# A change to a kernel

A Trainium2 kernel in raw Bass. Each change is traced through the code before it is run; then its result is given, and at the end why.

## The inputs

From the reference program:

~~~python
kernel_name = 'mk_decoder_postln_d4_seqx_r8_480f0d'
~~~

The reference program's inputs, by name, type and shape:

~~~text
x: float32 [8, 256, 256]
ctx_2048: float32 [8, 64, 256]
mask_BxS2_bk0: bool [8, 64]
L0_attn_W_qkv: float32 [768, 256]
L0_attn_b_qkv: float32 [768]
L0_attn_W_out: float32 [256, 256]
L0_attn_b_out: float32 [256]
L0_xattn_Wq: float32 [256, 256]
L0_xattn_bq: float32 [256]
L0_xattn_Wkv: float32 [256, 512]
L0_xattn_bkv: float32 [512]
L0_xattn_Wp: float32 [256, 256]
L0_xattn_bp: float32 [256]
L0_ffn_w1: float32 [704, 256]
L0_ffn_w2: float32 [704, 256]
L0_ffn_w3: float32 [256, 704]
L1_attn_w_qkv: float32 [5120, 256]
L1_attn_w_o: float32 [256, 2048]
L1_attn_q_norm_w: float32 [128]
L1_attn_q_norm_b: float32 [128]
L1_attn_k_norm_w: float32 [128]
L1_attn_k_norm_b: float32 [128]
L1_xattn_wq: float32 [256, 256]
L1_xattn_bq: float32 [256]
L1_xattn_wkv: float32 [512, 256]
L1_xattn_bkv: float32 [512]
L1_xattn_wp: float32 [256, 256]
L1_xattn_bp: float32 [256]
L1_ffn_w1: float32 [1024, 256]
L1_ffn_g1: float32 [256]
L1_ffn_w2: float32 [1024, 256]
L1_ffn_g2: float32 [256]
L1_ffn_w3: float32 [256, 1024]
L1_ffn_g3: float32 [1024]
L2_attn_Wq: float32 [256, 256]
L2_attn_Wk: float32 [256, 256]
L2_attn_Wv: float32 [256, 256]
L2_attn_Wo: float32 [256, 256]
L2_attn_rms_w: float32 [256]
L2_xattn_Wq: float32 [256, 256]
L2_xattn_Wg: float32 [256, 256]
L2_xattn_bg: float32 [256]
L2_xattn_Wkv: float32 [512, 256]
L2_xattn_Wo: float32 [256, 256]
L2_ffn_gate_w: float32 [1024, 256]
L2_ffn_gate_b: float32 [1024]
L2_ffn_val_w: float32 [1024, 256]
L2_ffn_val_b: float32 [1024]
L2_ffn_out_w: float32 [256, 1024]
L2_ffn_out_b: float32 [256]
L3_attn_Wq: float32 [256, 4096]
L3_attn_Wk: float32 [256, 512]
L3_attn_Wv: float32 [256, 512]
L3_attn_Wo: float32 [4096, 256]
L3_attn_q_norm_w: float32 [128]
L3_attn_k_norm_w: float32 [128]
L3_ffn_w_gate: float32 [1024, 256]
L3_ffn_w_up: float32 [1024, 256]
L3_ffn_w_down: float32 [256, 1024]
~~~

## The kernel

This version passes the check below. Parts that the changes do not touch are left out, as marked.

~~~python
from contextlib import ExitStack
import numpy as np
import concourse.bass as bass
from concourse import mybir
P = 128
SEQS = 8
TOK = 256
TT = TOK // P
DM = 256
KC = DM // P
CTX = 64
HEADS = 16
DH = DM // HEADS
PAD = 32
PCH = HEADS * PAD // P
WIDE = 128
F704, F1024 = 704, 1024
# ... lines 18 to 30 left out
BLOBS = [
# ... lines 32 to 34 left out
    ("L0F", [("w1", (KC, F704)), ("w2", (KC, F704)), ("w3", (6, DM))]),
    ("L1A", [("wq", (KC, 2048)), ("wg", (KC, 2048)), ("wk", (KC, 512)), ("wv", (KC, 512)), ("wo", (16, DM)),
             ("gb", (4, WIDE)), ("gbs", (4, WIDE)), ("cs", (TT, 2, WIDE))]),
    ("L1X", [("wq", (KC, DM)), ("wp", (KC, DM)), ("wk", (KC, DM)), ("wv", (KC, DM)),
             ("bq", (KC,)), ("bk", (KC,)), ("bv", (DM,)), ("bp", (DM,)), ("hm", (HEADS // KC,)), ("um", (2,))]),
    ("L1F", [("w1", (KC, F1024)), ("w2", (KC, F1024)), ("w3", (8, DM)), ("g1", (DM,)), ("g2", (DM,)), ("g3", (F1024,))]),
    ("L2A", [("wqk", (KC, 512)), ("wv", (KC, DM)), ("wo", (PCH, DM)), ("rms", (PCH,)), ("cs", (TT, 2, DM)),
# ... lines 42 to 48 stand in the diff
    ("L3F", [("w1", (KC, F1024)), ("w2", (KC, F1024)), ("w3", (8, DM)), ("h128", (P,))]),
]
CONSTS = [("ident", (P,)), ("causal", (P,)), ("cT", (KC, SEQS, CTX))]
def columns(shape):
# ... lines 53 to 67 left out
class Counted:
    def __init__(self, eng, own):
        self.eng, self.own, self.count = eng, own, {}
    def __call__(self, ins, sem=None, free=False):
        sem = self.own if sem is None else sem
        ins.then_inc(sem, 1)
        self.count[id(sem)] = self.count.get(id(sem), 0) + 1
        if not free:
            self.eng.wait_ge(sem, self.count[id(sem)])
class Core:
    def __init__(self, nc, ctx):
# ... lines 79 to 95 left out
        self.R = self.sb("R", [P, TT, DM])
        self.On = self.sb("On", [P, TT, DM])
        self.oT = self.sb("oT", [P, KC, TOK])
        self.st = self.sb("st", [P, TT, 6])
# ... lines 100 to 103 left out
        self.loaded = [ctx.enter_context(nc.semaphore(f"loaded_{name}")) for name, _ in BLOBS]
    def sb(self, name, shape, dt=F32):
        return self.ctx.enter_context(self.nc.sbuf_tensor("s_" + name, shape, dt))
    def bank(self, n, dt=F32):
        b = self.ps[:, n, :]
        return b if dt is F32 else b.bitcast(dt)
class Sublayer:
    def __init__(self, core, n):
        self.core, self.nc = core, core.nc
# ... lines 113 to 116 left out
        self.loaded = core.loaded[n]
        (self.x_copied, self.xT_made, self.xT_ready, self.y_made, self.var_ready, self.rstd_ready,
         self.vec_step, self.on_ready, self.oT_made, self.oT_ready, self.y_read) = self.sem(
# ... lines 120 to 125 left out
    def sb(self, name, shape, dt=F32):
        return self.ctx.enter_context(self.nc.sbuf_tensor(f"{self.tag}_{name}", shape, dt))
    def sem(self, *names):
        new = [self.ctx.enter_context(self.nc.semaphore(f"{self.tag}_{name}")) for name in names]
        self.sems += new
        return new
# ... lines 132 to 144 left out
    def pe_turn_x(self, pe, bank=0, t=0):
# ... lines 146 to 152 left out
    def act_xT(self, a, bank=0, t=0):
        c = self.core
        a.wait_ge(self.xT_made, t + 1)
        a.copy(c.XT[:], c.bank(bank).rearrange("p (k t) -> p k t", k=KC)).then_inc(self.xT_ready, 1)
# ... lines 157 to 167 left out
    def pe_project_on(self, pe, w, bank=1, t=0, tiles=range(TT)):
# ... lines 169 to 175 left out
    def act_oT(self, a, turn_bank=2, t=0):
        c = self.core
        a.wait_ge(self.oT_made, t + 1)
        a.copy(c.oT[:], c.bank(turn_bank).rearrange("p (k t) -> p k t", k=KC)).then_inc(self.oT_ready, 1)
    def vec_norm(self, v, i, bank, bias=None, apart=False):
# ... lines 181 to 210 left out
    def vec_add_y(self, v, at, bank, bias, t=0):
# ... lines 212 to 255 left out
def causal_scores(pe, c, bank, q, k, K=slice(0, P)):
# ... lines 257 to 266 left out
def sublayer_l0_attn(core, n, prefetch):
# ... lines 268 to 286 left out
    with Sublayer(core, n) as S:
# ... lines 288 to 297 left out
        (xb_ready, side_made, side_act, side_vec, scores_made, max_ready, exp_ready, turned, first_ready, second_ready,
         o_made, o_ready) = S.sem("xb_ready", "side_made", "side_act", "side_vec", "scores_made", "max_ready", "exp_ready",
# ... lines 300 to 353 left out
        def vec_side(v, x):
# ... lines 355 to 373 left out
            else:
                e.wait_ge(xb_ready, i + 1)
                v(e.tensor_tensor(c.R[:], Xb[:], halves, ALU.add), side_vec)
                S.vec_norm_stats(v)
        with nc.Block() as block:
# ... lines 379 to 382 left out
            def _(pe):
# ... lines 384 to 422 left out
                pe.wait_ge(S.loaded, 16)
# ... lines 424 to 435 left out
            def _(a):
                def exps(p):
# ... lines 438 to 440 left out
                    for x in range(2):
                        for j in range(TT):
                            cols = slice(0, P) if j == 0 else slice(P, 3 * P)
# ... lines 444 to 446 left out
                def take_first(p):
# ... lines 448 to 450 left out
                    a.copy(prT[:, p // 2 % 2, 2 * (p % 2), :], c.bank(4)[:, 0:3 * P]).then_inc(first_ready, 1)
                def take_out(q):
                    a.wait_ge(o_made, q + 1)
                    a.copy(OT[:, q // 4 % 2, q % 4, :], c.bank(6)[:, 0:TOK]).then_inc(o_ready, 1)
                a.wait_ge(S.loaded, 16)
# ... lines 456 to 467 left out
            def _(eng):
# ... lines 469 to 479 left out
                eng.wait_ge(S.loaded, 16)
# ... lines 481 to 515 left out
def sublayer_l0_cross(core, n, prefetch):
# ... lines 517 to 545 left out
    with Sublayer(core, n) as S:
        w = S.w
        row = S.sb("row", [P, TT, DM])
        kx = c.oT
        tmp = S.sb("tmp", [P, TT, DM])
        am, inv = (S.sb(x, [P, 2 * HEADS]) for x in ("am", "inv"))
# ... lines 552 to 575 left out
        def parts(j):
# ... lines 577 to 626 left out
        def vec_side(v, x):
# ... lines 628 to 636 left out
            else:
                e.wait_ge(xb_ready, i + 1)
# ... lines 639 to 663 left out
        with nc.Block() as block:
            @block.sync
            def _(sp):
                prefetch(sp)
                for p in range(U):
# ... lines 669 to 671 left out
                    sp.dma_start_transpose(out=pT[:, p % 4].rearrange("p x (t q) -> p (x t) q", q=P), in_=flat(pf[:, p % 4])).then_inc(
                        turned[p % 4], 16)
            @block.tensor
            def _(pe):
# ... lines 676 to 699 left out
                pe.wait_ge(S.loaded, 16)
# ... lines 701 to 731 left out
            def _(a):
# ... lines 733 to 742 left out
                a.wait_ge(S.loaded, 16)
# ... lines 744 to 747 left out
                for f in range(KC):
                    a.wait_ge(v_scaled, f + 1)
                    a.activation(vT[:, f, :], vT[:, f, :], ACT.Identity, bias=c.magic[:, 0:1], scale=vsc[:, f, 2:3]).then_inc(v_round, 1)
                for t in range(KT):
                    a.wait_ge(k_turned, t + 1)
                    a.copy(kT[:, :, t * P:(t + 1) * P], rows_of(K_TURN_BANK[t])).then_inc(kT_ready, 1)
# ... lines 754 to 762 left out
            def _(eng):
# ... lines 764 to 781 left out
                eng.wait_ge(S.loaded, 16)
# ... lines 783 to 790 left out
                for f in range(KC):
                    eng.wait_ge(vT_ready, f + 1)
                    a_, s_, i_ = (vsc[:, f, x:x + 1] for x in range(3))
# ... lines 794 to 817 left out
            def _(g):
# ... lines 819 to 832 left out
                for s in SLOTS:
# ... lines 834 to 836 left out
                    if i and s % PAIRS == 3:
                        if i > 1:
                            g.wait_ge(side_vec, vec_through(("Y+", i - 2)))
                        g.tensor_tensor(Xb[:], c.X[:, i * TT:(i + 1) * TT, :], over(w["bp"], TT), ALU.add).then_inc(xb_ready, 1)
# ... lines 841 to 843 left out
def mean_abs(S, parts, count, tot, mean, junk):
    nc, c = S.nc, S.core
    M = len(parts)
    sums_ready, last_sum_ready, sums_made = S.sem("sums_ready", "last_sum_ready", "sums_made")
# ... lines 848 to 851 left out
    def scalar(a):
        a.wait_ge(S.loaded, 16)
        a.activation(junk, parts[-1], ACT.Abs, accum_out=tot[:, M - 1:M]).then_inc(last_sum_ready, 1)
    def vector(v):
        e = v.eng
        e.wait_ge(S.loaded, 16)
        for m, part in enumerate(parts[:-1]):
# ... lines 859 to 862 left out
def ternary_weights(S, parts, outs, scale, inv):
    c = S.core
    inv_ready, part_rounded = S.sem("inv_ready", "part_rounded")
    def scalar(a):
        a.wait_ge(inv_ready, 1)
        for m, part in enumerate(parts):
            if m:
                a.activation(part, part, ACT.Identity, bias=c.magic[:, 0:1], scale=inv[:, m:m + 1]).then_inc(part_rounded, 1)
# ... lines 871 to 873 left out
        for m, part in enumerate(parts):
# ... lines 875 to 881 left out
def flat(ap):
    return ap.rearrange("p a b -> p (a b)")
def sublayer_l0_ffn(core, n, prefetch):
    nc, c = core.nc, core
    FCH = 6
    rows = [P] * 5 + [F704 - 5 * P]
    NS = SEQS
    with Sublayer(core, n) as S:
        w = S.w
        tot, mean, inv = (S.sb(x, [P, 4]) for x in ("tot", "mean", "inv"))
        sg = S.sb("sg", [P, 2, TOK])
        hT = S.sb("hT", [P, 2, FCH, TOK])
        gates_made, sig_ready, h_ready = S.sem("gates_made", "sig_ready", "h_ready")
        parts = [flat(w["w1"]), flat(w["w2"]), flat(w["w3"])]
# ... lines 896 to 915 left out
        with nc.Block() as block:
            @block.tensor
            def _(pe):
# ... lines 919 to 930 left out
                def down(t):
                    pe.wait_ge(h_ready, FCH * (t + 1))
# ... lines 933 to 965 left out
            def _(eng):
# ... lines 967 to 971 left out
                def hidden(t, m):
# ... lines 973 to 1003 left out
def sublayer_ternary_ffn(core, n, prefetch, kind):
    nc, c = core.nc, core
    NH = F1024 // 512
    FCH = F1024 // P
    norms, biases, hadamard = kind == "L1F", kind == "L2F", kind == "L3F"
# ... lines 1009 to 1029 stand in the diff
        h = S.sb("h", [P, HB, F1024])
        gt = S.sb("gt", [P, 2, 512])
        hiT = S.sb("hiT", [P, 2, F1024], BF16)
        if norms:
            xs = S.sb("xs", [P, DM])
# ... lines 1035 to 1041 stand in the diff
        (sums_ready, sums_made, inv_ready, part_ready, w_ready, xi_ready, xi_turned, xiT_ready, gu_made, silu_ready, gu_used,
         hscale_ready, hround_ready, hiT_ready, y_tile, xscale_ready, xround_ready) = S.sem(
            "sums_ready", "sums_made", "inv_ready", "part_ready", "w_ready", "xi_ready", "xi_turned", "xiT_ready", "gu_made",
            "silu_ready", "gu_used", "hscale_ready", "hround_ready", "hiT_ready", "y_tile", "xscale_ready", "xround_ready")
        last_sums_ready, rows_done = S.sem("last_sums_ready", "rows_done")
        last_stage = kind == "L3F"
        if norms:
# ... lines 1049 to 1055 stand in the diff
        parts = [flat(w["w1"]), flat(w["w2"]), flat(w["w3"])]
        warm = S.sb("warm", [P, 1])
        nmagic = S.sb("nmagic", [P, 1])
        count = 1.0 / (F1024 * DM)
        def row(t):
            return c.X[:, TT + t, :]
        with nc.Block() as block:
            @block.sync
            def _(sp):
                prefetch(sp)
                for t in range(NT):
                    sp.wait_ge(hround_ready, t + 1)
                    if t >= 2:
                        sp.wait_ge(hiT_ready, t - 1)
                    sp.dma_start_transpose(out=hqT[:, t % 2, :].rearrange("p (c q) -> p c q", q=P), in_=hq[:, t % 2, :]).then_inc(
# ... lines 1071 to 1075 left out
                    for i in range(SEQS - 3, SEQS):
                        sp.wait_ge(rows_done, TT * (i + 1))
                        store(c, sp, i)
            @block.tensor
# ... lines 1080 to 1090 stand in the diff
                    pe.wait_ge(xiT_ready, t + 1)
# ... lines 1092 to 1102 stand in the diff
                    if t:
                        pe.wait_ge(hround_ready, t)
                    for ch in range(FCH):
                        last = pe.transpose(c.bank(5 + ch // 4)[:, (ch % 4) * P:(ch % 4 + 1) * P],
# ... lines 1107 to 1116 left out
                def down(t):
# ... lines 1118 to 1122 left out
                    project(pe, c.bank(7)[:, 0:DM], lambda k: hiT[:, t % 2, k * P:(k + 1) * P],
                            lambda k: Wb[2][:, k, :], FCH).then_inc(y_tile, 1)
# ... lines 1125 to 1127 left out
                for s in range(NT + LAG):
# ... lines 1129 to 1139 left out
                    if not hadamard and s < NT:
                        turn_inputs(s)
            @block.scalar
            def _(a):
                def square_input(t):
                    if t:
                        a.wait_ge(xsum_ready, t)
# ... lines 1147 to 1161 stand in the diff
                        a.wait_ge(xi_ready, t - 1)
                    for q in range(XQ):
                        x = qx[:, q, :] if norms else row(t)
                        last = a.activation(xq[:, t % 2, q, :], x, ACT.Copy, scale=rq[:, t, q:q + 1])
                    last.then_inc(xround_ready, 1)
                def round_hidden(t):
                    a.wait_ge(hscale_ready, t + 1)
                    if hadamard:
                        x = c.ps[:, 5:7, :].rearrange("p a b -> p (a b)")
                    else:
                        x = qh[:] if norms else h[:, t % HB, :]
# ... lines 1173 to 1178 stand in the diff
                        a.activation(parts[m], parts[m], ACT.Tanh, scale=inv[:, m:m + 1]).then_inc(part_ready, 1)
                    elif m == 1:
                        a.activation(parts[1], parts[1], ACT.Identity, bias=c.magic[:, 0:1], scale=inv[:, 1:2]).then_inc(part_ready, 1)
                    elif m == 2:
                        a.activation(parts[2], parts[2], ACT.Identity, bias=c.magic[:, 0:1], scale=inv[:, 2:3]).then_inc(part_ready, 1)
                        a.wait_ge(part_ready, 2)
                        a.activation(flat(Wb[2][:]), parts[2], ACT.Identity, bias=nmagic[:, 0:1]).then_inc(part_ready, 1)
                if norms:
                    square_input(0)
                a.wait_ge(S.loaded, 16)
# ... lines 1189 to 1194 stand in the diff
                    a.activation(lnm[:, 0:3], mean[:, 0:3], ACT.Ln, bias=c.ones[:, 0:1], scale=-1.0).then_inc(ln_ready, 1)
                    prepare(0)
                else:
                    a.activation(warm[:], c.ones[:, 0:1], ACT.Silu)
                for s in range(NT + 4):
                    if 1 <= s <= NT:
# ... lines 1201 to 1208 left out
                    if 3 <= s < NT + 3:
                        round_hidden(s - 3)
                    if hadamard and 2 <= s < NT + 2:
                        for x in range(2):
                            a.wait_ge(u_turned, 2 * (s - 2) + x + 1)
                            a.copy(flat(uT[:, 4 * x:4 * x + 4, :]), c.bank(5 + x)).then_inc(uT_ready, 1)
# ... lines 1215 to 1221 stand in the diff
                        t = s - 4
                        a.wait_ge(hq_turned[t % 2], 16 * (t // 2 + 1))
                        if t >= 2:
                            a.wait_ge(y_tile, t - 1)
                        a.copy(hiT[:, t % 2, :], hqT[:, t % 2, :]).then_inc(hiT_ready, 1)
                    if norms and 1 <= s <= NT:
                        a.wait_ge(gu_used, s * NH)
# ... lines 1229 to 1233 left out
            def _(eng):
                v = Counted(eng, S.vec_step)
                def input_mean(t):
                    eng.wait_ge(xsum_ready, t + 1)
                    v(eng.tensor_scalar(ms[:, t, 0:1], ss[:, t, 0:1], 1.0 / DM, 1e-8, ALU.mult, ALU.add), xmean_ready)
                def input_factor(t):
# ... lines 1240 to 1246 stand in the diff
                    elif m == 2:
                        eng.wait_ge(part_ready, 3)
                        v(eng.tensor_scalar(out, out, -1.0, 1.0, ALU.max, ALU.min), w_ready, free=True)
                    else:
                        if m == 0:
                            v(eng.tensor_scalar(part, part, inv[:, 0:1], MAGIC, ALU.mult, ALU.add))
# ... lines 1253 to 1256 left out
                def scale_input(t):
# ... lines 1258 to 1266 left out
                    else:
                        v(eng.tensor_reduce(am[:, t, 0:1], row(t), AX.X, ALU.max, apply_absolute_value=True))
                        v(eng.tensor_scalar(am2[:, t, 0:XQ], am[:, t, 0:XQ], least, 1.0 / levels, ALU.max, ALU.mult))
                    v(eng.reciprocal(rc[:, t, 0:XQ], am2[:, t, 0:XQ]), None if norms else xscale_ready, free=not norms)
                    if norms:
                        v(eng.tensor_scalar(rq[:, t, 0:XQ], rc[:, t, 0:XQ], rr[:, t, 0:1], levels, ALU.mult, ALU.mult), xscale_ready, free=True)
                    if t:
                        input_factor(t)
                def quantize_input(t):
                    eng.wait_ge(xround_ready, t + 1)
# ... lines 1277 to 1302 stand in the diff
                        a_, b_ = (y.rearrange("p (g two x) -> p g two x", two=2, x=s * P) for y in (src, dst))
                        v(eng.tensor_tensor(b_[:, :, 0, :], a_[:, :, 0, :], a_[:, :, 1, :], ALU.add), free=True)
                        v(eng.tensor_tensor(b_[:, :, 1, :], a_[:, :, 0, :], a_[:, :, 1, :], ALU.subtract),
                          u_ready if s == 4 else None)
                        src, dst = dst, src
# ... lines 1308 to 1310 left out
                def scale_and_add(s):
                    t, o = s - 2, s - LAG
                    hidden, output = 0 <= t < NT, 0 <= o < NT
                    if hidden:
                        x = h[:, t % HB, :]
                        a_, b_, r_ = (y[:, t, 2:3] for y in (am, am2, rc))
                        if norms:
                            if t:
                                eng.wait_ge(hround_ready, t)
                            v(eng.tensor_tensor(qh[:], x, w["g3"], ALU.mult))
                            x = qh[:]
                        elif hadamard:
                            eng.wait_ge(had_made, t + 1)
                            x = c.ps[:, 5:7, :].rearrange("p a b -> p (a b)")
                        v(eng.tensor_reduce(a_, x, AX.X, ALU.max, apply_absolute_value=True), free=output)
# ... lines 1326 to 1342 stand in the diff
                            v(eng.tensor_scalar(rq[:, t, 2:3], r_, rr[:, t, 1:2], levels, ALU.mult, ALU.mult), hscale_ready, free=True)
                        v(eng.tensor_tensor(f[:, t, 2:3], b_, wsc[:, 2:3], ALU.mult))
                    if output:
                        v(eng.bn_aggr(c.mv[:, k, :], c.st[:, k, :]))
# ... lines 1347 to 1356 left out
                eng.wait_ge(S.loaded, 16)
# ... lines 1358 to 1363 left out
                eng.wait_ge(sums_made, 1)
                v(eng.tensor_scalar(mean[:, 0:3], c.bank(0)[:, 0:3], count, None, ALU.mult))
                if norms:
# ... lines 1367 to 1372 stand in the diff
                    v(eng.tensor_tensor(wsc[:, 0:3], lnp[:, 0:3], lnm[:, 0:3], ALU.subtract))
                    v(eng.tensor_scalar(wsc[:, 0:3], wsc[:, 0:3], 0.5 / levels, None, ALU.mult))
                weights(0)
                input_factor(0)
                for s in range(NT + LAG + 1):
                    if 1 <= s <= NT:
                        for hf in range(NH):
# ... lines 1380 to 1394 left out
                    if hadamard and 4 <= s < NT + 4:
                        clip_hidden(s - 4)
                    if s + 1 < NT:
                        scale_input(s + 1)
                    scale_and_add(s)
            @block.gpsimd
            def _(g):
# ... lines 1402 to 1410 stand in the diff
                        power(s + 1, 0, xmean_ready, xrr_ready)
                    if s >= LAG:
                        k = (s - LAG) % 2
# ... lines 1414 to 1416 left out
def sublayer_l1_cross(core, n, prefetch):
# ... lines 1418 to 1423 left out
    with Sublayer(core, n) as S:
# ... lines 1425 to 1437 left out
        am, sc, inv = (S.sb(x, [P, TT]) for x in ("am", "sc", "inv"))
# ... lines 1439 to 1445 left out
        (w_ready, w_turned, w_taken, ctx_ready, kv_made, xq_ready, q_made, q_ready, kd_ready, vd_ready, scores_made, diff_ready,
         exp_ready, turned, turned_ready, o_made, o_read, x_scaled, x_rounded, o_scaled, o_rounded, xb_ready, bqs_ready) = S.sem(
# ... lines 1448 to 1450 left out
        def quantize_rows(v, out, x, sem):
# ... lines 1452 to 1457 left out
            for k in range(TT):
                v(e.tensor_scalar(out[:, k, :], tmp[:, k, :], MAGIC, sc[:, k:k + 1], ALU.subtract, ALU.mult), sem, free=k == 0)
        def row_scales(v, out, x, sem):
# ... lines 1461 to 1463 left out
            v(e.reciprocal(out[:, 1, :], out[:, 0, :]), sem, free=True)
        def act_quantize(a, out, x, whole, scales, rounded, first, ready):
            for k in range(TT):
                a.activation(whole[:, k, :], x[:, k, :], ACT.Copy, scale=scales[:, 1, k:k + 1]).then_inc(rounded, 1)
            for k in range(TT):
                a.wait_ge(rounded, first + k + 1)
                a.activation(out[:, k, :], whole[:, k, :], ACT.Copy, scale=scales[:, 0, k:k + 1]).then_inc(ready, 1)
# ... lines 1471 to 1495 left out
        def act_q(a, b, t=0):
            a.wait_ge(q_made, t + 1)
            for ch in range(KC):
                a.activation(qT[:, b, ch, :], c.bank(0)[:, ch * TOK:(ch + 1) * TOK], ACT.Identity, bias=bqs[:, ch:ch + 1],
                             scale=DH ** -0.5).then_inc(q_ready, 1)
# ... lines 1501 to 1506 left out
        with nc.Block() as block:
# ... lines 1508 to 1511 left out
            def _(eng):
                v = Counted(eng, S.vec_step)
                eng.wait_ge(S.loaded, 16)
# ... lines 1515 to 1537 left out
            def _(pe):
                pe.wait_ge(S.loaded, 16)
# ... lines 1540 to 1560 left out
            def _(a):
                for t in range(len(rows)):
                    a.wait_ge(w_turned, t + 1)
                    out = (wqT if t < KC else wpT)[:, :, (t % KC) * P:(t % KC + 1) * P]
                    a.copy(out, c.bank(6 + t % 2)[:, 0:KC * P].rearrange("p (k t) -> p k t", k=KC)).then_inc(w_taken, 1)
# ... lines 1566 to 1579 left out
        with nc.Block() as block:
# ... lines 1581 to 1636 left out
            def _(a):
                def take(u):
# ... lines 1639 to 1641 left out
                    a.copy(pT[:, u % 2, :], c.bank(3)).then_inc(turned_ready, 1)
# ... lines 1643 to 1665 left out
            def _(eng):
# ... lines 1667 to 1688 left out
                def residual(i):
                    eng.wait_ge(S.y_made, i + 1)
                    eng.wait_ge(xb_ready, i + 1)
# ... lines 1692 to 1708 left out
            def _(g):
                for b in range(NS + 2):
# ... lines 1711 to 1715 left out
                    if b >= 2:
                        if b > 2:
                            g.wait_ge(S.y_read, b - 2)
                        g.tensor_tensor(Xb[:], c.X[:, (b - 1) * TT:b * TT, :], over(w["bp"], TT), ALU.add).then_inc(xb_ready, 1)
                        S.pool_rstd(g, b - 2)
        S.clear()
def sublayer_grouped_attn(core, n, prefetch, kind):
# ... lines 1723 to 1742 left out
    before = {(i, g): tasks[k - 1][1:] if k else None for k, (_, i, g) in enumerate(tasks)}
# ... lines 1744 to 1763 left out
    with Sublayer(core, n) as S:
# ... lines 1765 to 1773 left out
        st = S.sb("stats", [P, 4, 6])
# ... lines 1775 to 1778 left out
        hidden = S.sb("hidden", [P, 2 * P])
# ... lines 1780 to 1792 left out
        (v_made, v_ready, rows_made, sq_ready, stat_ready, pow_ready, nmr_ready, normed,
         rot_ready, side_made, side_taken, scores_made, max_ready, exp_ready, probs_ready, probs_turned, probsT_ready,
         o_made, o_used, part_made, part_added) = S.sem(
# ... lines 1796 to 1861 left out
        def act_norm(a, i, g, j):
# ... lines 1863 to 1866 left out
            for s in range(4):
                last = a.activation(qn[:, j, s * P:(s + 1) * P], c.bank(j)[:, s * P:(s + 1) * P], ACT.Identity,
                                    scale=rstd[:, j, 4 * slot(g) + s:4 * slot(g) + s + 1], bias=nmr[:, j, s:s + 1])
# ... lines 1870 to 1896 left out
        def vec_rotate(v, i, g, j):
# ... lines 1898 to 1906 left out
            src = heads_of(qn[:, j, :] if gated else c.bank(j), 4)
# ... lines 1908 to 1920 left out
        def pool_pow(p, i, g, j):
            r = number[i, g]
            p.wait_ge(stat_ready, TT * r + j + 1)
            src = var if gated else ve
            p.tensor_tensor(rstd[:, j, 4 * slot(g):4 * slot(g) + 4], src[:, j, :], c.mhalf[:, 0:4], ALU.pow).then_inc(pow_ready, 1)
        with nc.Block() as block:
# ... lines 1927 to 1930 left out
            def _(pe):
# ... lines 1932 to 1958 left out
                def part(u):
# ... lines 1960 to 1984 left out
            def _(a):
                def exps(u):
# ... lines 1987 to 1990 left out
                    for j in range(TT):
                        cols = slice(0, P) if j == 0 else slice(P, 3 * P)
                        last = a.activation(pr[:, u % 4, cols], ms[:, u % 2, cols], ACT.Exp, bias=nmx[:, h, j:j + 1],
                                            scale=-1.0, accum_out=sm[:, h, j:j + 1])
# ... lines 1995 to 2025 left out
            def _(eng):
                v = Counted(eng, S.vec_step)
                def maxima(u):
# ... lines 2029 to 2036 left out
                    for j in range(TT):
                        cols = slice(0, P) if j == 0 else slice(P, 3 * P)
                        last = eng.tensor_tensor_reduce(
                            out=ms[:, u % 2, cols], in0=s[:, cols], in1=hidden[:, P - j * P:2 * P],
                            scale=-1.0 if gated else nrs[:, j, 4 + h:5 + h], scalar=3e38, op0=ALU.add, op1=ALU.min,
# ... lines 2042 to 2120 left out
def sublayer_l2_attn(core, n, prefetch):
# ... lines 2122 to 2125 left out
    with Sublayer(core, n) as S:
        w = S.w
        rp = S.sb("rp", [P, 2, TT, HEADS * PAD])
# ... lines 2129 to 2179 left out
        def pe_piece(pe, x, t=0):
            n_ = 5 * t + x
# ... lines 2182 to 2187 left out
            for ch in range(2 if x < 4 else PCH):
                for j in range(TT if x < 4 else 1):
                    src = rp[:, x // 2, j, (x % 2 * 2 + ch) * P:(x % 2 * 2 + ch + 1) * P] if x < 4 else qr[:, ch * P:(ch + 1) * P]
# ... lines 2191 to 2423 left out
def sublayer_l2_cross(core, n, prefetch):
# ... lines 2425 to 2428 left out
    with Sublayer(core, n) as S:
# ... lines 2430 to 2435 left out
        gt = S.sb("gt", [P, 2, TT, DM])
        O = S.sb("O", [P, TT, DM])
        den, z = (S.sb(x, [P, TT, HEADS]) for x in ("den", "z"))
        (kv_made, k_min, k_exp, k_ready, sum_made, sum_ready, kv_copied, q_made, q_min, q_exp, q_ready, g_made, g_sum, g_ready,
         o_made) = S.sem(
            "kv_made", "k_min", "k_exp", "k_ready", "sum_made", "sum_ready", "kv_copied", "q_made", "q_min", "q_exp", "q_ready", "g_made",
            "g_sum", "g_ready", "o_made")
        with nc.Block() as block:
# ... lines 2444 to 2447 left out
            def _(pe):
                pe.wait_ge(S.loaded, 16)
# ... lines 2450 to 2484 left out
        with nc.Block() as block:
# ... lines 2486 to 2527 left out
            def _(a):
                for s in range(NS + 3):
# ... lines 2530 to 2532 left out
                    if 0 <= t < NS:
# ... lines 2534 to 2536 left out
                        a.activation(gt[:, t % 2], gt[:, t % 2], ACT.Tanh, scale=0.5).then_inc(g_ready, 1)
# ... lines 2538 to 2568 left out
                        v(eng.tensor_tensor(gt[:, t % 2], c.bank(2).rearrange("p (j d) -> p j d", j=TT), over(w["bg"], TT),
                                            ALU.add), g_sum, free=True)
# ... lines 2571 to 2595 left out
def sublayer_l3_cross(core, n, prefetch):
    nc, c = core.nc, core
    NS = SEQS
    with Sublayer(core, n) as S:
# ... lines 2600 to 2609 left out
        ci_ready, scores_made, max_ready, exp_ready, turned, turned_ready = S.sem(
            "ci_ready", "scores_made", "max_ready", "exp_ready", "turned", "turned_ready")
        with nc.Block() as block:
            @block.sync
            def _(sp):
                prefetch(sp)
                sp.wait_ge(S.loaded, 16)
# ... lines 2617 to 2624 left out
        with nc.Block() as block:
# ... lines 2626 to 2656 left out
            def _(a):
                for s in range(NS + 2):
                    t = s - 2
                    if t >= 0:
# ... lines 2661 to 2663 left out
                        a.copy(pT[:].rearrange("p j t -> p (j t)"), c.bank(2)[0:CTX, 0:TOK]).then_inc(turned_ready, 1)
# ... lines 2665 to 2724 left out
def build(nc, x, mask, const, blobs, out):
    ctx = ExitStack()
    with ctx:
        core = Core(nc, ctx)
        x_loaded = ctx.enter_context(nc.semaphore("x_loaded"))
        made = ctx.enter_context(nc.semaphore("made"))
        core.x_rest = ctx.enter_context(nc.semaphore("x_rest"))
        core.stored = ctx.enter_context(nc.semaphore("stored"))
        core.out = out.rearrange("b (t p) d -> p (b t) d", p=P)
        def load(sp, n):
            if n < len(BLOBS):
                entries = BLOBS[n][1]
                sp.dma_start(core.region[n % 2][:, 0:width(entries)], blobs[n]).then_inc(core.loaded[n], 16)
# ... lines 2738 to 2772 left out
def _kxn(w):
    return w.reshape(w.shape[0] // P, P, w.shape[1]).transpose(1, 0, 2)
def _rows(b):
# ... lines 2776 to 2781 stand in the diff
    return z.reshape(w.shape[:-1] + (HEADS * PAD,))
def _layout(a):
    out = {}
# ... lines 2785 to 2787 left out
    odd = np.arange(P) // DH % 2
# ... lines 2789 to 2793 left out
    w3 = np.zeros((6 * P, DM), np.float32)
# ... lines 2795 to 2798 left out
    inv = (np.float32(1.0) / np.float32(1e6) ** (np.arange(0, WIDE, 2, dtype=np.float32) / np.float32(WIDE))).astype(np.float32)
# ... lines 2800 to 2834 left out
    out["L1X"] = dict(wq=_kxn(a["L1_xattn_wq"]), wp=_kxn(a["L1_xattn_wp"]),
                      wk=_kxn(a["L1_xattn_wkv"][:DM].T), wv=_kxn(a["L1_xattn_wkv"][DM:].T),
                      bq=_cols(a["L1_xattn_bq"]), bk=_cols(a["L1_xattn_bkv"][:DM]),
                      bv=_rows(a["L1_xattn_bkv"][DM:]), bp=_rows(a["L1_xattn_bp"]),
                      hm=np.repeat(np.eye(P // DH, dtype=np.float32), DH, 0),
                      um=np.repeat(np.eye(2, dtype=np.float32), P // 2, 0))
# ... lines 2841 to 2847 stand in the diff
    out["L3F"] = dict(w1=_kxn(a["L3_ffn_w_gate"].T), w2=_kxn(a["L3_ffn_w_up"].T), w3=_kxn(a["L3_ffn_w_down"].T),
                      h128=(had / 32.0).astype(np.float32))
    return out
def kernel(**inputs):
    import concourse.bacc as _bacc
    from concourse.bass_utils import run_bass_kernel_spmd as _run
    a = {k: np.asarray(v) for k, v in inputs.items()}
    parts = _layout(a)
# ... lines 2856 to 2862 left out
    def blob(entries, part):
        flat = [np.asarray(part[name]).reshape(P, -1) if name in part else np.zeros((P, columns(shape)), np.float32)
# ... lines 2865 to 2877 left out
~~~

## The check

Each version is built for the chip and then run in the instruction-level simulator with its race detector on. The run must end, and the outputs must be finite and agree with the reference within bounds. A version can fail by a data race, a semaphore race, a deadlock, NaN or inf, wrong values, a read of memory that it has not written, or a refusal by the build. The simulator fills memory that was never written with NaN and refuses most reads of bytes that still belong to an earlier tile.

## Change 1, to the kernel above

~~~diff
--- before.py
+++ after.py
@@ -42,7 +42,8 @@
              ("qd", (HEADS,)), ("kd", (HEADS,)), ("dm", (HEADS, P)), ("hb", (P,))]),
     ("L2X", [("wq", (KC, DM)), ("wg", (KC, DM)), ("wk", (KC, DM)), ("wv", (KC, DM)), ("wo", (KC, DM)), ("bg", (DM,)),
              ("bd", (136,))]),
-    ("L2F", [("w1", (KC, F1024)), ("w2", (KC, F1024)), ("w3", (8, DM)), ("b1", (F1024,)), ("b2", (F1024,)), ("b3", (DM,))]),
+    ("L2F", [("w1", (KC, F1024)), ("w2", (KC, F1024)), ("w3", (8, DM)), ("b1", (F1024,)), ("b2", (F1024,)), ("b3", (DM,)),
+             ("bm", (4,))]),
     ("L3A", [("wq", (KC, 4096)), ("wk", (KC, 512)), ("wv", (KC, 512)), ("wo", (32, DM)), ("gb", (4, WIDE)),
              ("gbs", (4, WIDE)), ("cs", (TT, 2, WIDE))]),
     ("L3X", [("cr", (SEQS, DM))]),
@@ -1009,21 +1010,23 @@
     levels = 128.0 if hadamard else 127.0
     least = {"L1F": 1e-4, "L2F": 1e-5, "L3F": 1e-5}[kind]
     XQ = 2 if norms else 1
+    KX = KC + 1 if biases else KC
+    BROWS = 9
     NT = SEQS * TT
     LAG = 5
     HB = 3 if kind == "L2F" else 2
     with Sublayer(core, n) as S:
         w = S.w
         tot, mean, inv, wsc, lnp, lnm = (S.sb(x, [P, 4]) for x in ("tot", "mean", "inv", "wsc", "lnp", "lnm"))
-        Wb = [S.sb("w1b", [P, KC, F1024], BF16), S.sb("w2b", [P, KC, F1024], BF16), S.sb("w3b", [P, FCH, DM], BF16)]
+        Wb = [S.sb("w1b", [P, KX, F1024], BF16), S.sb("w2b", [P, KX, F1024], BF16), S.sb("w3b", [P, FCH, DM], BF16)]
         if norms:
             qx = S.sb("qx", [P, XQ, DM])
             qh = S.sb("qh", [P, F1024])
         xq = S.sb("xq", [P, 2, XQ, DM], I16)
         hq = S.sb("hq", [P, 2, F1024], I16)
         hqT = S.sb("hqT", [P, 2, F1024], I16)
-        xi = S.sb("xi", [P, 2, XQ, DM], BF16)
-        xiT = S.sb("xiT", [P, 2, XQ, KC, P], BF16)
+        xi = S.sb("xi", [P, 2, XQ, KX * P], BF16)
+        xiT = S.sb("xiT", [P, 2, XQ, KX, P], BF16)
         am, am2, rc = (S.sb(x, [P, NT, 3]) for x in ("am", "am2", "rc"))
         rq = S.sb("rq", [P, NT, 3]) if norms else rc
         f = S.sb("f", [P, NT, 3])
@@ -1035,7 +1038,10 @@
             hs = S.sb("hs", [P, F1024])
             ss, ms, rr = (S.sb(x, [P, NT, 2]) for x in ("ss", "ms", "rr"))
         if biases:
-            up = S.sb("up", [P, 512])
+            rem = h[:, 0:2, :]
+            piece = hq[:].bitcast(BF16)
+            rp = S.sb("rp", [P, 2, 2])
+            xb = S.sb("xb", [P, 2, DM])
         if hadamard:
             hb = S.sb("hb", [P, 2, F1024])
             uT = S.sb("uT", [P, FCH, P])
@@ -1049,7 +1055,8 @@
             ln_ready, xsum_ready, xmean_ready, xrr_ready, hsum_ready, hmean_ready, hrr_ready = S.sem(
                 "ln_ready", "xsum_ready", "xmean_ready", "xrr_ready", "hsum_ready", "hmean_ready", "hrr_ready")
         if biases:
-            pre_ready, = S.sem("pre_ready")
+            piece_ready, rem_ready, brow_ready, xi_zeroed, rp_step, rp_ready, xb_ready, xb_used = S.sem(
+                "piece_ready", "rem_ready", "brow_ready", "xi_zeroed", "rp_step", "rp_ready", "xb_ready", "xb_used")
         if hadamard:
             u_ready, u_turned, uT_ready, had_made = S.sem("u_ready", "u_turned", "uT_ready", "had_made")
         hq_turned = S.sem("hq_turned_0", "hq_turned_1")
@@ -1080,11 +1087,13 @@
             def _(pe):
                 def turn_inputs(t):
                     pe.wait_ge(xi_ready, t + 1)
+                    if biases:
+                        pe.wait_ge(rp_ready, t + 1)
                     if t:
                         pe.wait_ge(xiT_ready, t)
-                    o = c.bank(0, BF16)[:, 0:2 * KC * P].rearrange("p (q k t) -> p q k t", q=2, k=KC)
+                    o = c.bank(0, BF16)[:, 0:XQ * KX * P].rearrange("p (q k t) -> p q k t", q=XQ, k=KX)
                     for q in range(XQ):
-                        for k in range(KC):
+                        for k in range(KX):
                             last = pe.transpose(o[:, q, k, :], xi[:, t % 2, q, k * P:(k + 1) * P], c.idb[:])
                     last.then_inc(xi_turned, 1)
                 def gates(t, hf):
@@ -1092,11 +1101,13 @@
                     g = t * NH + hf
                     if g == 0:
                         pe.wait_ge(w_ready, 2)
+                        if biases:
+                            pe.wait_ge(brow_ready, 2)
                     if g >= 2:
                         pe.wait_ge(gu_used, g - 1)
                     for u in range(2):
                         last = project(pe, c.bank(1 + 2 * (g % 2) + u), lambda k: xiT[:, t % 2, u if norms else 0, k, :],
-                                       lambda k: Wb[u][:, k, hf * 512:(hf + 1) * 512])
+                                       lambda k: Wb[u][:, k, hf * 512:(hf + 1) * 512], KX)
                     last.then_inc(gu_made, 1)
                 def turn_hidden(t):
                     pe.wait_ge(u_ready, t + 1)
@@ -1147,15 +1158,11 @@
                     a.activation(xs[:], row(t), ACT.Square, accum_out=ss[:, t, 0:1]).then_inc(xsum_ready, 1)
                 def silu(t, hf):
                     g = t * NH + hf
-                    if biases:
-                        a.wait_ge(pre_ready, g + 1)
-                        a.activation(gt[:, g % 2, :], gt[:, g % 2, :], ACT.Silu).then_inc(silu_ready, 1)
-                    else:
-                        if g >= 2:
-                            a.wait_ge(gu_used, g - 1)
-                        a.wait_ge(gu_made, g + 1)
-                        a.activation(gt[:, g % 2, :], c.bank(1 + 2 * (g % 2)), ACT.Silu,
-                                     scale=f[:, t, 0:1]).then_inc(silu_ready, 1)
+                    if g >= 2:
+                        a.wait_ge(gu_used, g - 1)
+                    a.wait_ge(gu_made, g + 1)
+                    a.activation(gt[:, g % 2, :], c.bank(1 + 2 * (g % 2)), ACT.Silu,
+                                 scale=f[:, t, 0:1]).then_inc(silu_ready, 1)
                 def round_input(t):
                     a.wait_ge(xscale_ready, t + 1)
                     if t >= 2:
@@ -1173,6 +1180,16 @@
                     if t >= 2:
                         a.wait_ge(hq_turned[t % 2], 16 * (t // 2))
                     a.activation(hq[:, t % 2, :], x, ACT.Copy, scale=rq[:, t, 2:3]).then_inc(hround_ready, 1)
+                def bias_rows(n_):
+                    for u, name in enumerate(("b1", "b2")):
+                        if n_ == 0:
+                            a.copy(piece[:, u, :], w[name]).then_inc(piece_ready, 1)
+                        elif n_ == 1:
+                            a.wait_ge(rem_ready, u + 1)
+                            a.copy(piece[:, u, :], rem[:, u, :]).then_inc(piece_ready, 1)
+                        else:
+                            a.wait_ge(rem_ready, 3 + u)
+                            a.activation(Wb[u][:, KC, :], rem[:, u, :], ACT.Copy, scale=w["bm"][:, 2 + u:3 + u]).then_inc(brow_ready, 1)
                 def prepare(m):
                     a.wait_ge(inv_ready, 1)
                     if norms:
@@ -1189,6 +1206,9 @@
                 for m in (2, 1):
                     a.activation(flat(Wb[2][:]), parts[m], ACT.Abs, accum_out=tot[:, m:m + 1]).then_inc(last_sums_ready, 1)
                     a.wait_ge(last_sums_ready, 3 - m)
+                if biases:
+                    for n_ in range(3):
+                        bias_rows(n_)
                 if norms:
                     a.wait_ge(inv_ready, 1)
                     a.activation(lnp[:, 0:3], mean[:, 0:3], ACT.Ln, bias=c.ones[:, 0:1]).then_inc(ln_ready, 1)
@@ -1215,7 +1235,7 @@
                     if s < NT:
                         a.wait_ge(xi_turned, s + 1)
                         a.copy(xiT[:, s % 2, :, :, :].rearrange("p q k t -> p (q k t)"),
-                               c.bank(0, BF16)[:, 0:XQ * KC * P]).then_inc(xiT_ready, 1)
+                               c.bank(0, BF16)[:, 0:XQ * KX * P]).then_inc(xiT_ready, 1)
                     if s == 0:
                         prepare(2)
                     if 4 <= s < NT + 4 and not hadamard:
@@ -1240,7 +1260,7 @@
                     b_ = am2[:, t, 0:XQ] if norms else am2[:, t, 0:1].to_broadcast([P, 2])
                     v(eng.tensor_tensor(f[:, t, 0:2], b_, wsc[:, 0:2], ALU.mult))
                 def weights(m):
-                    part, out = parts[m], flat(Wb[m][:])
+                    part, out = parts[m], flat(Wb[m][:, 0:KC] if m < 2 else Wb[m][:])
                     if norms:
                         eng.wait_ge(part_ready, m + 1)
                         v(eng.tensor_scalar(out, part, MAGIC, MAGIC, ALU.add, ALU.subtract), w_ready, free=True)
@@ -1277,26 +1297,20 @@
                     if t >= 2:
                         eng.wait_ge(xi_turned, t - 1)
                     x = xq[:, t % 2].rearrange("p q d -> p (q d)")
-                    o = xi[:, t % 2].rearrange("p q d -> p (q d)")
+                    o = xi[:, t % 2, 0, 0:DM] if biases else xi[:, t % 2].rearrange("p q d -> p (q d)")
+                    if biases and t == 0:
+                        eng.wait_ge(xi_zeroed, 1)
                     v(eng.tensor_scalar(o, x, levels - 1.0 if hadamard else levels, None, ALU.min), xi_ready, free=True)
                 def gate_times_up(t, hf):
                     g = t * NH + hf
                     cols = slice(hf * 512, (hf + 1) * 512)
-                    bg, bu = c.bank(1 + 2 * (g % 2)), c.bank(2 + 2 * (g % 2))
+                    bu = c.bank(2 + 2 * (g % 2))
                     eng.wait_ge(gu_made, g + 1)
-                    if biases:
-                        v(eng.scalar_tensor_tensor(out=gt[:, g % 2, :], in0=bg, scalar=f[:, t, 0:1], in1=w["b1"][:, cols],
-                                                   op0=ALU.mult, op1=ALU.add), pre_ready, free=True)
-                        v(eng.scalar_tensor_tensor(out=up[:], in0=bu, scalar=f[:, t, 1:2], in1=w["b2"][:, cols],
-                                                   op0=ALU.mult, op1=ALU.add))
-                        eng.wait_ge(silu_ready, g + 1)
-                        if t >= HB:
-                            eng.wait_ge(hround_ready, t - HB + 1)
-                        v(eng.tensor_tensor(h[:, t % HB, cols], up[:], gt[:, g % 2, :], ALU.mult), gu_used)
-                    else:
-                        eng.wait_ge(silu_ready, g + 1)
-                        v(eng.scalar_tensor_tensor(out=h[:, t % HB, cols], in0=bu, scalar=f[:, t, 1:2], in1=gt[:, g % 2, :],
-                                                   op0=ALU.mult, op1=ALU.mult), gu_used)
+                    eng.wait_ge(silu_ready, g + 1)
+                    if biases and t >= HB:
+                        eng.wait_ge(hround_ready, t - HB + 1)
+                    v(eng.scalar_tensor_tensor(out=h[:, t % HB, cols], in0=bu, scalar=f[:, t, 1:2], in1=gt[:, g % 2, :],
+                                               op0=ALU.mult, op1=ALU.mult), gu_used)
                 def across_chunks(t):
                     src, dst = h[:, t % HB, :], hb[:, t % 2, :]
                     for s in (1, 2, 4):
@@ -1326,17 +1340,18 @@
                     if output:
                         eng.wait_ge(y_tile, o + 1)
                         R, k = c.R[:, o % 2, :], o % 2
-                        v(eng.scalar_tensor_tensor(out=R, in0=c.bank(7)[:, 0:DM], scalar=f[:, o, 2:3], in1=row(o),
-                                                   op0=ALU.mult, op1=ALU.add))
                         if biases:
-                            v(eng.tensor_tensor(R, R, w["b3"], ALU.add), free=hidden)
+                            eng.wait_ge(xb_ready, o + 1)
+                        v(eng.scalar_tensor_tensor(out=R, in0=c.bank(7)[:, 0:DM], scalar=f[:, o, 2:3],
+                                                   in1=xb[:, o % 2, :] if biases else row(o), op0=ALU.mult, op1=ALU.add),
+                          xb_used if biases else None)
                     if hidden and norms:
                         eng.wait_ge(hrr_ready, t + 1)
                         v(eng.tensor_scalar(b_, a_, rr[:, t, 1:2], least, ALU.mult, ALU.max), free=output)
                     elif hidden:
-                        v(eng.tensor_scalar(b_, a_, least, 1.0 / levels, ALU.max, ALU.mult), free=output and not biases)
+                        v(eng.tensor_scalar(b_, a_, least, 1.0 / levels, ALU.max, ALU.mult), free=output)
                     if output:
-                        v(eng.bn_stats(c.st[:, k, :], R), free=hidden and biases)
+                        v(eng.bn_stats(c.st[:, k, :], R))
                     if hidden:
                         v(eng.reciprocal(r_, b_), None if norms else hscale_ready, free=not norms)
                         if norms:
@@ -1367,6 +1382,12 @@
                     v(eng.tensor_scalar(wsc[:, 0:3], mean[:, 0:3], 1e-8, None, ALU.add))
                 else:
                     v(eng.tensor_scalar(wsc[:, 0:3], mean[:, 0:3], 1e-5, None, ALU.max))
+                if biases:
+                    for n_ in range(2):
+                        for u, name in enumerate(("b1", "b2")):
+                            eng.wait_ge(piece_ready, 2 * n_ + u + 1)
+                            v(eng.scalar_tensor_tensor(out=rem[:, u, :], in0=piece[:, u, :], scalar=w["bm"][:, n_:n_ + 1],
+                                                       in1=rem[:, u, :] if n_ else w[name], op0=ALU.mult, op1=ALU.add), rem_ready)
                 v(eng.reciprocal(inv[:, 0:3], wsc[:, 0:3]), inv_ready)
                 if norms:
                     eng.wait_ge(ln_ready, 2)
@@ -1402,9 +1423,37 @@
                 def power(t, k, mean_ready, ready):
                     g.wait_ge(mean_ready, t + 1)
                     g.tensor_tensor(rr[:, t, k:k + 1], ms[:, t, k:k + 1], c.mhalf[:, 0:1], ALU.pow).then_inc(ready, 1)
+                p = Counted(g, rp_step) if biases else None
+                def inverse_scales(t):
+                    cols = xi[:, t % 2, 0, DM:DM + 2 * BROWS].rearrange("p (u a b) -> p u a b", u=2, a=3)
+                    g.wait_ge(xscale_ready, t + 1)
+                    if t == 0:
+                        g.wait_ge(inv_ready, 1)
+                    if t >= 2:
+                        g.wait_ge(xi_turned, t - 1)
+                    p(g.tensor_tensor(rp[:, 0, :], rc[:, t, 0:1].to_broadcast([P, 2]), inv[:, 0:2], ALU.mult))
+                    for a_ in range(3):
+                        src = rp[:, a_ % 2, :]
+                        wide = src.rearrange("p (u o) -> p u o", o=1).broadcast_to([P, 2, 3])
+                        if a_ < 2:
+                            p(g.tensor_copy(cols[:, :, a_, :], wide))
+                            p(g.tensor_tensor(rp[:, 1 - a_ % 2, :], src, cols[:, :, a_, 0], ALU.subtract))
+                        else:
+                            g.tensor_copy(cols[:, :, a_, :], wide).then_inc(rp_ready, 1)
+                def rows_and_bias(t):
+                    if t >= 2:
+                        g.wait_ge(xb_used, t - 1)
+                    g.tensor_tensor(xb[:, t % 2, :], row(t), w["b3"], ALU.add).then_inc(xb_ready, 1)
+                if biases:
+                    p(g.memset(xi[:], 0.0), xi_zeroed)
+                    g.wait_ge(S.loaded, 16)
                 if norms:
                     power(0, 0, xmean_ready, xrr_ready)
                 for s in range(NT + LAG):
+                    if biases and s < NT:
+                        inverse_scales(s)
+                    if biases and 3 <= s < NT + 3:
+                        rows_and_bias(s - 3)
                     if norms and 2 <= s < NT + 2:
                         power(s - 2, 1, hmean_ready, hrr_ready)
                     if norms and s + 1 < NT:
@@ -2776,6 +2825,11 @@
     return np.broadcast_to(b.reshape(1, -1), (P, b.size))
 def _cols(b):
     return b.reshape(-1, P).T
+def _bias_masks():
+    r = np.arange(P)
+    part = r % 3
+    m = [-1.0 * (part >= 1), -1.0 * (part >= 2), r < 9, (r >= 9) & (r < 18)]
+    return np.stack([np.asarray(x, np.float32) for x in m], 1)
 def _pad_heads(w):
     z = np.zeros(w.shape[:-1] + (HEADS, PAD), w.dtype)
     z[..., :DH] = w.reshape(w.shape[:-1] + (HEADS, DH))
@@ -2841,7 +2895,7 @@
     out["L1F"] = dict(w1=_kxn(a["L1_ffn_w1"].T), w2=_kxn(a["L1_ffn_w2"].T), w3=_kxn(a["L1_ffn_w3"].T),
                       g1=_rows(a["L1_ffn_g1"]), g2=_rows(a["L1_ffn_g2"]), g3=_rows(a["L1_ffn_g3"]))
     out["L2F"] = dict(w1=_kxn(a["L2_ffn_gate_w"].T), w2=_kxn(a["L2_ffn_val_w"].T), w3=_kxn(a["L2_ffn_out_w"].T),
-                      b1=_rows(a["L2_ffn_gate_b"]), b2=_rows(a["L2_ffn_val_b"]), b3=_rows(a["L2_ffn_out_b"]))
+                      b1=_rows(a["L2_ffn_gate_b"]), b2=_rows(a["L2_ffn_val_b"]), b3=_rows(a["L2_ffn_out_b"]), bm=_bias_masks())
     had = np.array([[1.0]])
     while had.shape[0] < P:
         had = np.block([[had, had], [had, -had]])
~~~

### Trace

1. The hunks, in order.
- `BLOBS`: L2F gains `bm`, 4 columns.
- `KX = KC + 1` (3 for L2F), `BROWS = 9`. `Wb[0]`, `Wb[1]`, `xi` and `xiT` gain a third chunk.
- `up` goes. New are `rem = h[:, 0:2, :]`, `piece = hq[:].bitcast(BF16)`, `rp`, `xb`.
- `pre_ready` goes. Eight semaphores come.
- `turn_inputs` waits `rp_ready` and writes `XQ * KX * P` bf16 columns of bank 0.
- `gates` waits `brow_ready` 2 and contracts over `KX` chunks.
- `silu` always reads bank 1 or 3.
- ScalarE `bias_rows(0..2)` writes `piece` and `Wb[u][:, KC, :]`.
- The `xiT` copy widens.
- `weights` writes `Wb[m][:, 0:KC]`.
- `quantize_input` writes `xi[..., 0:DM]`, after `xi_zeroed`.
- `gate_times_up` loses its bias arm.
- `scale_and_add` reads `xb`, and two `free` flags change.
- VectorE writes `rem` four times.
- GpSimd gains a memset, `inverse_scales`, `rows_and_bias`.
- Host: `_bias_masks`.

2. Shapes. Bank 0 receives 1 × 3 × 128 bf16 = 768 bytes, inside 2 KiB. For L1F, 2 × 2 × 128 is unchanged. `cols` covers columns 256 to 273 of 384, with (u a b) = 2 × 3 × 3 = 18. Growth per partition is 4096 bytes for `Wb`, 512 for `xi`, 512 for `xiT` and 2048 for `xb`, less 2048 for `up`. The region sizes are left out, so no total can be formed.

3. Prologue counts. ScalarE `bias_rows(0)` brings `piece_ready` to 1, 2. VectorE waits `piece_ready` 1, 2 for n_=0 and brings `rem_ready` to 1, 2. `bias_rows(1)` waits `rem_ready` 1 and 2 before it overwrites `piece[:, u]`, giving 3, 4. VectorE waits 3, 4 and gives `rem_ready` 3, 4. `bias_rows(2)` waits 3 + u, giving `brow_ready` 2. Each `rem` write is a non-free `v`, so the in-place read at n_=1 is ordered. `sums_made` needs the Abs sums issued before `bias_rows`, and `inv_ready` follows the `rem` loop while `prepare` follows `bias_rows`. No cycle.

4. Aliases. Does `rem` collide with `h`, or `piece` with `hq`? `gate_times_up(0,0)` writes `h[:, 0]` after `gu_made` 1, and `gates` g=0 waits `brow_ready` 2, the completion of both `rem` reads. `round_hidden(0)` waits `hscale_ready` 1, which VectorE raises after its `piece` reads completed at `rem_ready` 4. Both close.

5. Arithmetic. With b = p0 + p1 + p2, `bm[:,0]` is −1 for part ≥ 1, so `rem` is b or b − p0. The second `piece` on part-2 rows is bf16(b − p0), removed by `bm[:,1]`. Row r then holds part r % 3. Column a·3 + b of `cols` becomes partition a·3 + b after the transpose, so rows 0 to 8 sum all nine products for u=0, and rows 9 to 17 for u=1, matching masks `r < 9` and `9 <= r < 18`. The factor is `rc · inv` = 1/(`am2` · `wsc`) = 1/f, so f · (sum + b/f) restores the bias. Rows 18 to 127 are zero on both sides through the memset and the masks.

6. `Wb[u][:, KC, :]`. The Abs junk goes to `Wb[2]`. `weights` now writes chunks 0 and 1 only, so the VectorE and ScalarE writes are disjoint. The reduction for `tot[:, 0]` is left out.

7. `inverse_scales`. t=0: waits `xscale_ready` 1 and `inv_ready` 1, and the memset is waited by `p` on `xi_zeroed`. t=2: waits `xi_turned` 1, freeing slot 0. t=15: waits `xi_turned` 14, the transpose of t=13 in slot 1. Inside, a_=0 reads `rp[:,0]` and writes `rp[:,1]`, a_=1 the reverse, each with a wait on `rp_step`. a_=2 reads `rp[:, 0, :]` in `g.tensor_copy(...).then_inc(rp_ready, 1)`, and GpSimd never waits on `rp_ready`. The next `inverse_scales(t+1)` opens by writing `rp[:, 0, :]`. What orders that write after the read?
- t+1 = 1: the only wait is `xscale_ready` 2, raised by `scale_input(1)` at VectorE trip s=0, before any `gu_made` wait. Nothing printed ties it to `rp_ready` 1.
- t+1 = 2: `xi_turned` 1 implies `rp_ready` 1, while the pending copy is number 2.
So no semaphore orders this write-after-read. The Trainium skill, "GPSIMD Engine Reference", states that the queue is strict FIFO with core k serving its own 16 partitions, and warns about a read of partitions that another core wrote. Both instructions span all 128 partitions in place, so each core reads its share before it overwrites it. The suspicion closes on per-core order alone, which leaves a risk with the detector.

8. `rows_and_bias`. t=0 is issued at GpSimd trip 3 and consumed at VectorE trip 5 behind `xb_ready` 1. t=2 waits `xb_used` 1, raised at VectorE trip 5. t=15 waits 14. Does the read of `row(t)` precede the later overwrite of that row? The norm output depends on `R`, written after `xb_ready` o+1. Deadlock test: GpSimd trip 5 runs `inverse_scales(5)` first, needing `xscale_ready` 6 (VectorE trip 4), then waits `xb_used` 1. VectorE trip 5 needs `gu_made` for tile 4, hence `rp_ready` 5, from GpSimd trip 4. The chain advances.

9. `silu` and `gate_times_up`. The removed arm carried `pre_ready`. Now `silu` waits `gu_used` g−1 before rewriting `gt[:, g % 2]` and `gu_made` g+1 before its bank read. TensorE reuses banks after `gu_used` g−1, which follows `silu_ready`. ScalarE reads bank 1 or 3, VectorE bank 2 or 4. The `hround_ready` t−2 wait stays. `f[:, t, 0:1]` is now read on ScalarE. `input_factor(t)` is a non-free `v` issued after the `xscale_ready` increment. `quantize_input(t)` raises `xi_ready` only if it is called after that, and its call lies in the left-out lines 1380 to 1394. The visible loop calls `scale_input(s + 1)` late in trip s, and `quantize_input` needs `xround_ready` t+1, which needs `xscale_ready` t+1 from inside `scale_input`, so it must follow the whole function for t ≥ 1. For t=0, `input_factor(0)` precedes `gu_made` 1 through the order of the lines: it stands before the loop that calls `quantize_input`.

10. `free` flags in `scale_and_add`, middle trip. The reduce into `a_` is free. The `R` write now counts on `xb_used` and waits that semaphore, not `vec_step`. Next `tensor_scalar(b_, a_, ...)` reads `a_`. Before the change, the `R` write waited `vec_step` at a count that included the reduce. Now, between the reduce and this read, the waits are `y_tile`, `xb_ready` and `xb_used`. The Trainium skill, "PSUM — Partial Sum Buffer", calls the VectorE queue strict FIFO, and engine-attached increments fire at completion. The wait on `xb_used` is a wait on a later instruction of the same engine, so the reduce is behind it. `b_` is free, then `bn_stats` waits `vec_step` with every earlier count, covering `reciprocal(r_, b_)` and `bn_aggr`.

11. Weighing. Counts, aliases and arithmetic close. Two accesses rest on engine order: the `rp[:, 0, :]` rewrite of step 7, which has no semaphore at all, and the `a_` read of step 10, closed by the non-free wait on `xb_used`. The first is the riskiest, and per-core FIFO order on identical partitions closes it. Neither is a certain fault. The forecast is a pass, with a reported data race the likeliest alternative.

Verdict before the run: it passes the check (chance of passing: 62 in 100).

### Result

The version failed with a data race.

~~~text
RaceCondition: Single-core race (core 0)
WRITE(L2F_rp) without proper synchronization with prior op READ(L2F_rp) which is Pool instruction #400, but this WRITE is only synchronized with Pool instructions through #399.
Prior Instruction I-26234 :  PL TensorCopy wait:S[L2F_rp_step]>=5 out=[dt.bfloat16@L2F_xi_set+262:[[768, 128], [9, 2], [1, 3]]] in=[dt.float32@L2F_rp_set:[[4, 128], [1, 2], [0, 3]]]  update:S[L2F_rp_ready]++1
Current Instruction I-26236 :  PL TensorTensor wait:S[L2F_xscale_ready]>=2 out=[dt.float32@L2F_rp_set:[[4, 128], [1, 2]]] in=[dt.float32@L2F_rc_set+3:[[48, 128], [0, 2]], dt.float32@L2F_inv_set:[[4, 128], [1, 2]]] op=AluOpType.mult  update:S[L2F_rp_step]++1
~~~

## Trying a fix

Step 7 found this: Pool instruction #400, I-26234, is the `a_ == 2` copy raising `rp_ready`; I-26236 is the next tile's multiply, waiting only for `xscale_ready` 2, with Pool synchronized through #399. The repair must wait for that copy before `rp[:, 0, :]` is rewritten.

~~~diff
--- before.py
+++ after.py
@@ -1428,4 +1428,6 @@
                     cols = xi[:, t % 2, 0, DM:DM + 2 * BROWS].rearrange("p (u a b) -> p u a b", u=2, a=3)
                     g.wait_ge(xscale_ready, t + 1)
+                    if t:
+                        g.wait_ge(rp_ready, t)
                     if t == 0:
                         g.wait_ge(inv_ready, 1)
~~~

Each tile raises `rp_ready` once, so the wait for `t` covers the previous tile's last copy, already issued on GpSimd; it adds no cycle and no space. Copies inside a tile are covered by `rp_step`. The message came at tile 1, so later accesses remain untried: the `a_` read behind `xb_used`, the `xb` slots, and the accuracy of the bias rows. A pass is likely, with wrong values or a later race as the alternatives. Chance of passing: 82 in 100.

The patched version passed the check.

The run confirms that `g.wait_ge(rp_ready, t)` cures the reported race; the patched version was not run on a chip. The whole change stays, and only the overlap of a tile's last copy with the next tile's product is given up. The forecast's "Copies inside a tile are covered by `rp_step`" is false for the third copy, which raises only `rp_ready`. The pass also shows that the accesses left in doubt, and the accuracy, satisfy the check.

## Why change 1 failed

The deciding rule comes from the message: in this check, a write to bytes that an earlier instruction of the same engine reads, here GpSimd, needs a wait or an explicit drain that covers the reader, and queue order does not count. Nothing protected these lines before, since both are new in this change.

The message is stricter than the Trainium skill. "GPSIMD Engine Reference" has each core serve its own 16 partitions and start the next instruction on finishing its share, and it warns of reads of another core's writes. Both instructions here keep to the same partitions, so likely only the checker objects (not run on a chip).

The trace in hindsight. Step 7 wrote "So no semaphore orders this write-after-read", then dismissed it: "The suspicion closes on per-core order alone". Step 11 ranked it riskiest and still forecast a pass. Step 7 did name "a risk with the detector", but step 11's claim that per-core FIFO order "closes it" is false for the check. The unchecked assumption was that the race detector credits queue order on GpSimd. An argument about the chip was used to settle a question about the check.

The printed code pointed the other way. `Counted` waits on the engine's own increment unless `free` is set, and the other five instructions of `inverse_scales` go through `p`. The bare `then_inc(rp_ready, 1)` was the exception, and the gap between tiles 0 and 1 stands on every schedule.

Step 7 also credited "strict FIFO" to the GPSIMD page; that wording stands in "PSUM — Partial Sum Buffer". Step 2 omitted the 16 bytes of `rp`, which changes nothing. The second doubt, the `a_` read of step 10, is unchanged in the patched version, so the check accepts it.

To carry over. Where a raw Bass change rewrites bytes that the same engine read earlier, as with a scratch buffer reused on every loop trip, check that the earlier read is covered by a wait or an explicit drain before the write. If only queue order stands between them, expect the race detector to report it, even on GpSimd with identical partitions.
